# A change to a kernel

A Trainium2 kernel in raw Bass. Each change is traced through the code before it is run; then its result is given, and at the end why.

## The inputs

From the reference program:

~~~python
kernel_name = 'mk_adaln_d2_jaxref_r8_0ae4ef'
~~~

The reference program's inputs, by name, type and shape:

~~~text
L0_attn_x: float32 [4, 1024, 128]
L0_attn_Wxproj: float32 [96, 128]
L0_attn_Wdt: float32 [1, 64]
L0_attn_bdt: float32 [1]
L0_attn_Wxs: float32 [16, 128]
L0_attn_A_log: float32 [1, 16]
L0_attn_Wout: float32 [128, 16]
L0_attn_Dp: float32 [128]
L0_ffn_Wg: float32 [16, 128]
L0_ffn_W1: float32 [16, 128, 128]
L0_ffn_b1: float32 [16, 128]
L0_ffn_W2: float32 [16, 128, 128]
L0_ffn_b2: float32 [16, 128]
L0_ffn_W3: float32 [16, 128, 128]
L0_ffn_b3: float32 [16, 128]
L0_c: float32 [4, 128]
L0_wmod: float32 [128, 768]
L1_attn_Wq: float32 [128, 128]
L1_attn_Wk: float32 [128, 128]
L1_attn_Wv: float32 [128, 128]
L1_attn_Wo: float32 [128, 128]
L1_attn_rel_emb: float32 [32, 16]
L1_ffn_ln1_w: float32 [128]
L1_ffn_ln1_b: float32 [128]
L1_ffn_q_w: float32 [128, 128]
L1_ffn_q_b: float32 [128]
L1_ffn_k_w: float32 [128, 128]
L1_ffn_k_b: float32 [128]
L1_ffn_v_w: float32 [128, 128]
L1_ffn_v_b: float32 [128]
L1_ffn_o_w: float32 [128, 128]
L1_ffn_o_b: float32 [128]
L1_ffn_ln2_w: float32 [128]
L1_ffn_ln2_b: float32 [128]
L1_ffn_router_w: float32 [128, 16]
L1_ffn_fc1_w: float32 [16, 128, 512]
L1_ffn_fc1_b: float32 [16, 512]
L1_ffn_fc2_w: float32 [16, 512, 128]
L1_ffn_fc2_b: float32 [16, 128]
L1_c: float32 [4, 128]
L1_wmod: float32 [128, 768]
~~~

## The kernel

This version passes the check below. Parts that the changes do not touch are left out, as marked.

~~~python
from contextlib import ExitStack
import concourse.bass as bass
from concourse import mybir
F32 = mybir.dt.float32
BF16 = mybir.dt.bfloat16
I32 = mybir.dt.int32
ALU = mybir.AluOpType
ACT = mybir.ActivationFunctionType
AX = mybir.AxisListType
P = 128
B, L, D = 4, 1024, 128
TOK = B * L
NT = TOK // P
TB = L // P
CH = 512
NCH = TOK // CH
# ... lines 17 to 21 left out
H, HD = 16, 8
HG = 4
NG = H // HG
VA = HD + 1
NBK = 32
STRIP = 512
NEAR = 3 * P
FF = 512
CAP = 2 * (TOK // E)
KEEP = 1.0 - 0.2
NEG = -1.0e30
# ... lines 33 to 39 stand in the diff
        self.eng, self.sem, self.at, self.base = eng, sem, 0, 0
    def link(self, ins):
        ins.then_inc(self.sem, 1)
        self.at += 1
        self.eng.wait_ge(self.sem, self.base + self.at)
def col(tensor, t):
# ... lines 46 to 48 left out
def load_and_modulate(nc, k, m):
    with ExitStack() as c:
# ... lines 51 to 53 left out
        diag = c.enter_context(nc.sbuf_tensor("diag", [P, len(k.row_of), B, D], F32))
# ... lines 55 to 62 left out
        chain = nc.alloc_semaphore("mod_chain")
# ... lines 64 to 67 left out
        with nc.Block() as block:
            @block.sync
            def _(sp):
                sp.dma_start(cT[:, 0, :], m["c0T"]).then_inc(loaded, 16)
                sp.dma_start(cT[:, 1, :], m["c1T"]).then_inc(loaded, 16)
                sp.dma_start(k.cst[:], m["consts"]).then_inc(loaded, 16)
# ... lines 74 to 78 left out
            def _(act):
                act.wait_ge(loaded, 5 * 16)
                nc.scalar.activation(cS[:], cT[:], ACT.Silu).then_inc(silu_done, 1)
                for i in range(len(k.row_of)):
                    act.wait_ge(rows_ready, i + 1)
                    nc.scalar.copy(k.row[:, i, :, :].rearrange("p b d -> p (b d)"), k.ps[:, i, :]).then_inc(rows_kept, 1)
            @block.tensor
            def _(pe):
# ... lines 87 to 93 left out
                for i in range(len(k.row_of)):
                    pe.wait_ge(diag_ready, 4 * (i + 1))
                    nc.tensor.matmul(k.ps[:, i, :], k.ones[:], diag[:, i, :, :].rearrange("p b d -> p (b d)"),
                                     start=True, stop=True).then_inc(rows_ready, 1)
            @block.vector
            def _(dve):
# ... lines 100 to 109 left out
                ch.link(nc.vector.tensor_scalar(t2[:], g, -0.25, None, ALU.min))
                ch.link(nc.vector.tensor_tensor(t2[:], t2[:], t0[:], ALU.mult))
                ch.link(nc.vector.tensor_tensor(g, t1[:], t2[:], ALU.add))
                for i, (l, r) in enumerate(k.row_of):
                    for b in range(B):
# ... lines 115 to 120 stand in the diff
    return ins
def combine(nc, k, ch, mean, var, dif, var_ready):
    stats = k.stats
    me, mo, qe, qo = (stats[:, :, j] for j in (1, 4, 2, 5))
    ch.link(nc.vector.tensor_tensor(mean[:], me, mo, ALU.add))
# ... lines 126 to 135 left out
def normalise(nc, k, tag, src, dst, scale_of, shift_of, loads, measured=0):
    QT = CH // P
    SLOTS = 4
    with ExitStack() as c:
        def sb(name, shape, dt=F32):
            return c.enter_context(nc.sbuf_tensor(tag + name, shape, dt))
        mean, var, rstd, dif, shift = (sb(n, [P, NT]) for n in ("mean", "var", "rstd", "dif", "shift"))
        xn = sb("xn", [P, SLOTS, QT, D])
        var_ready, sd_ready, chain, rstd_ready, dve_xn, pool_xn, turned, kept = (
            nc.alloc_semaphore(tag + n) for n in ("var_r", "sd", "chain", "rstd", "dve_xn", "pool_xn", "turned", "kept"))
        with nc.Block() as block:
            block.sync(loads)
            @block.vector
            def _(dve):
                ch = Chain(dve, chain)
                if measured < NT:
                    ch.link(measure(nc, k, src, range(measured, NT)))
                combine(nc, k, ch, mean, var, dif, var_ready)
                scales(nc, dve, ch, var, mean, rstd, shift, sd_ready, rstd_ready)
                for i in range(NCH):
                    if i >= SLOTS:
                        dve.wait_ge(turned, i - SLOTS + 1)
                    for j in range(QT - 1):
                        t = i * QT + j
                        nc.vector.tensor_scalar(xn[:, i % SLOTS, j, :], src[:, t, :], col(mean, t), col(rstd, t),
                                                ALU.subtract, ALU.mult).then_inc(dve_xn, 1)
            @block.gpsimd
            def _(pool):
# ... lines 164 to 171 left out
            def _(act):
# ... lines 173 to 180 left out
            def _(pe):
# ... lines 182 to 192 left out
def scan_sublayer(nc, k, m):
    with ExitStack() as c:
        def sb(name, shape, dt=F32):
            return c.enter_context(nc.sbuf_tensor("ss_" + name, shape, dt))
# ... lines 197 to 205 left out
        loaded, dtw, dtw_kept, proj, chain, act_done, y_ready, aready = (
            nc.alloc_semaphore("ss_" + n) for n in
# ... lines 208 to 211 left out
        def loads(sp):
# ... lines 213 to 218 left out
        with nc.Block() as block:
            @block.tensor
            def _(pe):
# ... lines 222 to 224 left out
                for i in range(4):
                    for half in range(2):
                        for b in range(B):
                            w = wdtx[:] if i == 0 else wp[:, i - 1, :]
                            at = b * L + half * CH
# ... lines 230 to 234 left out
                for t in range(NT):
                    b, bank = t // TB, t // 4
# ... lines 237 to 242 left out
            def _(act):
# ... lines 244 to 254 left out
            def _(dve):
# ... lines 256 to 287 left out
def rank(nc, ch, v, n, before, js):
    for j in js:
# ... lines 290 to 293 left out
        if j:
            ins = nc.vector.tensor_tensor(before[:, :, 0:j, j], vj.broadcast_to([P, CT, j]), v[:, :, 0:j], ALU.is_gt)
        ins.then_inc(ch.sem, 1)
        ch.at += 1
    ch.eng.wait_ge(ch.sem, ch.base + ch.at)
def first_mixture(nc, k, m, by_distance):
    GR, PER, TOPG, TOPK, ROUTE = 4, E // 4, 2, 4, 2.5
    with ExitStack() as c:
        def sb(name, shape, dt=F32):
            return c.enter_context(nc.sbuf_tensor("gm_" + name, shape, dt))
        w1, w3, w2 = (sb(n, [P, E, D]) for n in ("w1", "w3", "w2"))
        bias, b2, wg = sb("bias", [P, 2, E]), sb("b2", [E, D]), sb("wg", [P, E])
        sg, hc = sb("sg", [P, 2, CH]), sb("hc", [P, 2, CH])
# ... lines 307 to 310 left out
        wT = sb("wT", [E, CH])
# ... lines 312 to 315 left out
        zero = sb("zero", [P, CH])
        row1 = sb("row1", [1, L], BF16)
        zero_set, cleared = nc.alloc_semaphore("gm_zero_set"), nc.alloc_semaphore("gm_cleared")
        (gate_in, loaded, logits, sig, chain, w_ready, w_turned, wT_ready, b2_done, y_begun, up, silu, prod, down,
         added, gated_step) = (
            nc.alloc_semaphore("gm_" + n) for n in
# ... lines 322 to 328 left out
        def loads(sp):
            by_distance.load(sp, m)
            sp.dma_start(wg[:], m["gate_w"]).then_inc(gate_in, 16)
            for t, name in ((w1, "w1"), (w3, "w3"), (w2, "w2"), (bias, "bias"), (b2, "b2")):
                sp.dma_start(t[:], m["ffn_" + name]).then_inc(loaded, 16)
        normalise(nc, k, "n1", k.x, k.hT, lambda b: k.mod[:, 0, CB, b:b + 1], lambda b: k.mod[:, 0, SB, b:b + 1], loads,
                  measured=NT)
        with nc.Block() as block:
# ... lines 337 to 343 stand in the diff
                             allow_slow_non_contiguous=True).then_inc(cleared, 16)
                sp.dma_start(k.rows_out[0:2 * TOK, :].rearrange("(a p q) d -> p a (q d)", p=P, q=CH // D),
# ... lines 346 to 354 stand in the diff
                    pe.wait_ge(prod, n + 1)
                    tok = bass.ds(chunk * CH, CH)
                    nc.tensor.matmul(k.ps[:, A + e % 2, :], w1[:, e, :], k.hT[:, tok], start=True, stop=True)
                    nc.tensor.matmul(k.ps[:, C + e % 2, :], w3[:, e, :], k.hT[:, tok], start=True, stop=True).then_inc(up, 1)
                def lower(n, e):
# ... lines 360 to 365 left out
                def turn_weights(chunk):
                    pe.wait_ge(w_ready, chunk + 1)
                    for j in range(CT):
                        ins = nc.tensor.transpose(k.ps[0:E, WT, j * P:(j + 1) * P],
                                                  wc[:, j, :],
                                                  k.cst[:, C_ID:C_ID + P])
# ... lines 372 to 380 left out
                for bank, tiles in ((O, range(CT)), (G, range(CT, NT))):
                    for t in tiles:
                        ins = nc.tensor.matmul(k.ps[:, bank, t * E:(t + 1) * E], k.hT[:, t * P:(t + 1) * P], wg[:], start=True, stop=True)
# ... lines 384 to 404 left out
            def _(act):
# ... lines 406 to 437 left out
            def _(dve):
# ... lines 439 to 493 left out
                links = ch.at - 2
                product(0, 0)
                def chunk_of(chunk, more):
                    n0 = chunk * E
                    if more:
                        ch.base, ch.at = (chunk + 1) * links, 2
# ... lines 500 to 504 left out
                        add(n0 + e, chunk, e)
                        if not more and e < (NT - CT) // 2:
                            dve.wait_ge(gated_step, 2 * (2 * e // CT) + 3)
                            measure(nc, k, k.x, (2 * e, 2 * e + 1))
                chunks(dve, chunk_of)
# ... lines 510 to 518 stand in the diff
                    with pool.Fori(0, L // CH) as half:
                        chunk = b * (L // CH) + half
                        tiles = bass.ds(chunk * CT, CT)
                        pool.wait_ge(added, (chunk + 1) * E + 2)
                        gate = k.row[:, 5, bass.ds(b, 1), :].broadcast_to([P, CT, D])
                        pool.wait_ge(gated_step, 2 * chunk + 1)
# ... lines 525 to 527 left out
def attention_inputs(nc, m, a, c):
    def sb(name, shape):
        return c.enter_context(nc.sbuf_tensor(a.tag + name, shape, F32))
    a.w, a.bias, a.vb = sb("w", [P, 3, D]), sb("bias", [P, 2]), sb("vb", [P, D])
    a.w_in = nc.alloc_semaphore(a.tag + "w_in")
    a.loads = [nc.alloc_semaphore(a.tag + f"loads{g}") for g in range(NG)]
    def loads(sp):
        sp.dma_start(a.w[:], m[a.tag + "w"]).then_inc(a.w_in, 16)
        sp.dma_start(a.bias[:], m[a.tag + "bias"]).then_inc(a.w_in, 16)
        sp.dma_start(a.vb[:], m[a.tag + "vb"].broadcast_to([P, D])).then_inc(a.w_in, 16)
        if a.causal:
            sp.dma_start(a.ob[:].rearrange("p b d -> p (b d)"), m["ca_ob"].broadcast_to([P, D])).then_inc(a.w_in, 16)
    return loads
def projection(nc, k, a):
    tag = a.tag + "pr_"
    SLOTS = 3
    FLIPS = H * NEAR // CH
    w, bias = a.w, a.bias
    half = SLOTS * 2 * CH
    full, rest = (a.low[:, x:x + half].rearrange("p (s o n) -> p s o n", s=SLOTS, o=2) for x in (0, half))
    parts = a.ring[:].rearrange("p r n -> p (r n)")[:, 0:2 * 2 * 3 * L // 2].bitcast(BF16).rearrange(
# ... lines 549 to 552 left out
    whole, part1, rest1, part2, rest2 = (
        [nc.alloc_semaphore(tag + f"{n}{o}") for o in "qk"] for n in ("whole", "part1_", "rest1_", "part2_", "rest2_"))
    scale = (HD ** -0.5, 1.0)
    PER = L // CH
    def flips(i):
        return range(i * FLIPS // NCH, (i + 1) * FLIPS // NCH)
    def part(o, n, i):
# ... lines 560 to 575 left out
    def tensor(pe):
        pe.wait_ge(loaded, (4 if a.causal else 3) * 16)
# ... lines 578 to 602 left out
    def first_rest(eng, o, i):
# ... lines 604 to 607 left out
        eng.tensor_tensor(rest[:, s, o, :], full[:, s, o, :], part(o, 0, i), ALU.subtract).then_inc(rest1[o], 1)
    def third_part(eng, o, i):
        s = i % SLOTS
        eng.wait_ge(part2[o], i + 1)
        eng.tensor_tensor(part(o, 2, i), rest[:, s, o, :], part(o, 1, i), ALU.subtract).then_inc(rest2[o], 1)
    def scalar(act):
        for i in range(NCH + 1):
            for o in range(2):
                if i < NCH:
# ... lines 617 to 620 left out
                    nc.scalar.copy(part(o, 0, i), full[:, s, o, :]).then_inc(part1[o], 1)
                if i:
                    s = (i - 1) % SLOTS
                    act.wait_ge(rest1[o], i)
                    nc.scalar.copy(part(o, 1, i - 1), rest[:, s, o, :]).then_inc(part2[o], 1)
            if not a.causal and i < NCH:
                for f in flips(i):
                    act.wait_ge(flipped, f + 1)
                    nc.scalar.copy(near[:, f * CH:(f + 1) * CH], k.ps[:, 6 + f % 2, :]).then_inc(near_kept, 1)
        for s in range(2):
            act.wait_ge(stored[s], B // 2 * 6 * 16)
    def gpsimd(pool):
# ... lines 633 to 641 left out
        if not a.causal:
            pool.wait_ge(near_kept, FLIPS)
    def vector(dve):
        nc.vector.memset(a.v[:, :, :, HD:VA], 1.0).then_inc(ones_set, 1)
        dve.wait_ge(loaded, (4 if a.causal else 3) * 16)
        for i in range(NCH + 1):
# ... lines 648 to 656 left out
            if i < NCH:
                dve.wait_ge(v_done, i + 1)
                out = a.v[:, 4 * i:4 * i + 4, :, 0:HD]
                src = k.ps[:, 4 + i % 2, :].rearrange("p (t h d) -> p t h d", h=H, d=HD)
                row = a.vb[:].rearrange("p (t h d) -> p t h d", t=1, d=HD).broadcast_to([P, 4, H, HD])
                nc.vector.tensor_tensor(out, src, row, ALU.add).then_inc(v_kept, 1)
            if i:
                third_part(nc.vector, 0, i - 1)
    first = Core()
# ... lines 666 to 682 stand in the diff
    causal, tag = a.causal, a.tag + "at_"
    RING = 16
    LAG = 2
    NV = 1 if causal else 3
    NBANK = 3
    AHEAD = 0.17
    GAP = 3
    def pieces():
        order = ([0, 1, 2, 3, 4, 5, 6, 7],) * 2 if causal else ([1, 5, 2, 6, 0, 7, 3, 4], [3, 0, 6, 1, 5, 2, 7, 4])
        out = []
        for half in range(2):
            for i in order[half]:
                q0, q1 = half * CH, (half + 1) * CH
                if causal:
                    q0 = max(q0, i * P)
                if q0 < q1:
                    out.append((i, half, q0, q1))
        return out
# ... lines 701 to 707 stand in the diff
        i, half, q0, q1 = PIECES[n]
        lo, hi = max(q0, (i - 1) * P), min(q1, (i + 2) * P)
        return (lo, hi) if lo < hi and not causal else None
    def segments(n):
        i, half, q0, q1 = PIECES[n]
        if causal:
            return [(0, q0, q1)]
        cuts = [(2, q0, min(q1, (i - 1) * P)), (0, max(q0, (i - 1) * P), min(q1, (i + 2) * P)), (1, max(q0, (i + 2) * P), q1)]
        return [s for s in cuts if s[1] < s[2]]
    def value_parts(n):
        segs = segments(n)
        if len(segs) == 1 and segs[0][2] - segs[0][1] > P:
            var, s0, s1 = segs[0]
            mid = s0 + (s1 - s0) // P // 2 * P
# ... lines 722 to 735 stand in the diff
        for n, x in enumerate(ends):
# ... lines 737 to 743 stand in the diff
        return out
    NEARS = [n for n in range(NP_) if near(n)]
    with ExitStack() as c:
        def sb(name, shape, dt=F32):
            return c.enter_context(nc.sbuf_tensor(tag + name, shape, dt))
# ... lines 749 to 755 stand in the diff
        vs = a.low[:, 0:2 * NV * TB * HG * 32].rearrange("p (s v t h d) -> p s v t h d", s=2, v=NV, t=TB, h=HG)
        few = a.low[:, 0:(B - 1) * P].rearrange("p (b q) -> p b q", b=B - 1)
        osb = sb("osb", [P, L])
# ... lines 759 to 767 stand in the diff
            return 64 * (j % 2), j // 2
        def unit(b, g):
            return b * NG + g
        def after(b, g):
            return (b, g + 1) if g < NG - 1 else (b + 1, 0)
        def before(b, g):
            return (b, g - 1) if g else (b - 1, NG - 1)
        def units(eng, one):
            one(0, 0)
            with eng.Fori(0, B - 1) as b:
                for g in range(1, NG):
                    one(b, g)
                one(b + 1, 0)
            for g in range(1, NG):
                one(B - 1, g)
        def is_first(b, g):
            return isinstance(b, int) and b == 0 and g == 0
        def is_last(b, g):
            return isinstance(b, int) and b == B - 1 and g == NG - 1
        def bank_of(g, t):
            return (g * NB_ + t) % NBANK
        def bank_free(g, t):
            if t >= NBANK:
                return t - NBANK + 1
            last = (g - 1) % NG
            return max(x + 1 - NB_ for x in range(NB_) if bank_of(last, x) == bank_of(g, t) and x + 1 - NB_ <= 0)
        first = projection(nc, k, a)
        with nc.Block() as block:
            @block.sync
            def _(sp):
                first.sync(sp)
                def largest(b, g):
                    sp.wait_ge(a_read, (unit(b, g) + 1) * NA_)
                    for j in range(HG):
                        base, pair = place(j)
                        sp.dma_start(qop[base + ROWS:base + ROWS + 1, g, pair, :],
                                     negm[j * TB:(j + 1) * TB, :]).then_inc(mrow[g], 16)
                def store(b, g):
                    u = unit(b, g)
                    sp.wait_ge(o_copied, 2 * (u + 1))
                    for j in range(HG):
                        sp.dma_start(a.o[b, g * HG + j, :, :], osb[32 * j:32 * j + VA, :]).then_inc(stored, 16)
                def invert():
                    sp.wait_ge(pv_done, (unit(B - 1, NG - 2) + 1) * NP_)
                    sp.wait_ge(stored, unit(B - 1, 0) * HG * 16)
# ... lines 813 to 817 left out
                def step(b, g):
                    far = after(*after(b, g))
                    if not (isinstance(far[0], int) and far[0] == B):
                        if not is_first(b, g):
                            sp.wait_ge(pv_done, unit(b, g) * NP_ - LAG)
                        load_operands(sp, k, a, *far)
# ... lines 824 to 831 left out
                sp.wait_ge(stored, B * NG * HG * 16)
                sp.wait_ge(few_out, (B - 1) * 16)
            @block.tensor
            def _(pe):
                first.tensor(pe)
                def top_turn(b, g, n):
                    turn = unit(b, g) * NA_ + n
                    slot = A_BANK + 2 * ((g * NA_ + n) % 2)
                    if n == 0:
# ... lines 841 to 880 stand in the diff
                    u = unit(b, g)
                    parts = value_parts(n)
                    if part == 0:
                        if n == 0:
                            pe.wait_ge(vs_ready, u + 1)
                        if n == first_of[half] and not (is_first(b, g) and half == 0):
                            pe.wait_ge(o_copied, 2 * u + half)
                        pe.wait_ge(exped, u * NB_ + (n + 1) * HG)
                        if n in NEARS:
                            pe.wait_ge(scaled, u * len(NEARS) + NEARS.index(n) + 1)
                    for x, (var, s0, s1) in enumerate(parts[part]):
                        for j in range(HG):
                            ins = nc.tensor.matmul(k.ps[32 * j:32 * j + 32, O_BANK, s0 - half * CH:s1 - half * CH],
                                                   vs[:, g % 2, var, i, j, :], ring[:, (n % (RING // HG)) * HG + j, s0 - q0:s1 - q0],
                                                   start=(n == first_of[half] and part == 0 and x == 0),
                                                   stop=(n == last_of[half] and x == len(parts[part]) - 1 and (part == 1 or not parts[1])),
                                                   skip_group_check=True)
                    if part == 1 or not parts[1]:
                        ins.then_inc(pv_done, 1)
                TOPS = plan_tops()
                def run(b, g):
                    for n in range(NP_):
                        if n >= LAG:
# ... lines 904 to 920 stand in the diff
                    top_turn(0, 1, n)
                units(pe, run)
                for n in range(NP_ - LAG, NP_):
                    for part in range(2):
                        if value_parts(n)[part]:
                            value_turn(B - 1, NG - 1, n, part)
            @block.vector
            def _(dve):
                first.vector(dve)
                def tops(b, g):
                    for n in range(NA_):
                        turn = unit(b, g) * NA_ + n
                        slot = A_BANK + 2 * ((g * NA_ + n) % 2)
                        dve.wait_ge(a_filled, turn + 1)
                        if n == NA_ - 1:
                            if not is_first(b, g):
# ... lines 937 to 947 stand in the diff
            @block.scalar
            def _(act):
                first.scalar(act)
                def copy_out(b, g, half):
                    u = unit(b, g)
                    if half == 0 and not is_first(b, g):
                        act.wait_ge(stored, u * HG * 16)
                    act.wait_ge(pv_done, u * NP_ + last_of[half] + 1)
                    nc.scalar.copy(osb[:, half * CH:(half + 1) * CH], k.ps[:, O_BANK, :]).then_inc(o_copied, 1)
                def exps(b, g):
                    u = unit(b, g)
                    for t in range(NB_):
                        n = t // HG
                        i, half, q0, q1 = PIECES[n]
                        if t == LAG * HG and not is_first(b, g):
# ... lines 963 to 969 stand in the diff
                                             ACT.Exp).then_inc(exped, 1)
                units(act, exps)
                copy_out(B - 1, NG - 1, 1)
            @block.gpsimd
            def _(pool):
                first.gpsimd(pool)
                def values(b, g):
                    s = g % 2
                    src = a.v[:, bass.ds(b * TB, TB), g * HG:(g + 1) * HG, :]
                    ins = nc.gpsimd.tensor_copy(vs[:, s, 0, :, :, 0:VA], src)
                    if not causal:
                        for var, f in ((1, a.left), (2, a.right)):
                            by = f[:, g * HG:(g + 1) * HG].unsqueeze(1).unsqueeze(3).broadcast_to([P, TB, HG, VA])
                            ins = nc.gpsimd.tensor_tensor(vs[:, s, var, :, :, 0:VA], src, by, ALU.mult)
                    ins.then_inc(vs_ready, 1)
                def next_values(b, g):
                    if is_last(b, g):
                        return
                    if not is_first(b, g):
                        pool.wait_ge(pv_done, unit(b, g) * NP_)
                    values(*after(b, g))
                def bias(b, g):
                    u = unit(b, g)
                    for n in NEARS:
                        i, half, q0, q1 = PIECES[n]
# ... lines 995 to 997 left out
                        for j in range(HG):
                            pool.wait_ge(exped, u * NB_ + n * HG + j + 1)
                            w = ring[:, (n * HG + j) % RING, lo - q0:hi - q0]
                            ins = nc.gpsimd.tensor_tensor(w, w, a.near[:, g * HG + j, lo - (i - 1) * P:hi - (i - 1) * P], ALU.mult)
                        ins.then_inc(scaled, 1)
# ... lines 1003 to 1005 left out
                units(pool, next_values if causal else bias)
def weight_sums(a, b):
    return bass.AP(a.o.tensor, b * H * VA * L + HD * L, [[VA * L, H], [P, L // P], [1, P]])
def join_heads(nc, k, m, a, dst, before):
    tag = a.tag + "jo_"
    with ExitStack() as c:
# ... lines 1012 to 1018 left out
        with nc.Block() as block:
            @block.sync
            def _(sp):
                def load_num(b):
                    sp.dma_start(num[:, b, :], bass.AP(a.o.tensor, b * H * VA * L, [[VA * L, H], [L, HD], [1, L]])).then_inc(loaded[b], 16)
                def load_den(b):
                    sp.dma_start(den[:, b, :], bass.AP(a.o.tensor, b * H * VA * L + HD * L, [[VA * L, H], [0, HD], [1, L]])).then_inc(loaded[b], 16)
                sp.dma_start(few[:], weight_sums(a, B - 1)).then_inc(few_in, 16)
                sp.dma_start(wo[:], m[a.tag + "wo"].unsqueeze(1).broadcast_to([P, B, D])).then_inc(wo_in, 16)
# ... lines 1028 to 1037 left out
            def _(dve):
# ... lines 1039 to 1054 left out
            def _(pool):
# ... lines 1056 to 1059 left out
            def _(pe):
# ... lines 1061 to 1071 left out
class BiasByDistance:
    def __init__(self, nc, k, c):
        def sb(name, shape):
            return c.enter_context(nc.sbuf_tensor("rb_" + name, shape, F32))
        self.nc, self.k = nc, k
        self.near, self.left, self.right = sb("near", [P, H, NEAR]), sb("left", [P, H]), sb("right", [P, H])
        self.rel, self.top, self.strip = sb("rel", [NBK, H]), sb("top", [H, 1]), sb("strip", [H, STRIP])
        self.rel_in, self.picked, self.top_ready, self.strip_ready, self.strip_out, self.spread = (
            nc.alloc_semaphore("rb_" + n) for n in ("rel_in", "picked", "top", "strip_r", "strip_out", "spread"))
# ... lines 1081 to 1097 left out
    def largest(self, dve, bank):
        dve.wait_ge(self.picked, 1)
        self.nc.vector.tensor_reduce(self.top[:], self.k.ps[0:H, bank, :], AX.X, ALU.max, negate=True).then_inc(self.top_ready, 1)
    def exps(self, act, bank):
        act.wait_ge(self.top_ready, 1)
        self.nc.scalar.activation(self.strip[:], self.k.ps[0:H, bank, :], ACT.Exp, bias=self.top[:]).then_inc(self.strip_ready, 1)
def biased_attention(nc, k, m, by_distance):
    a = Core()
    a.tag, a.causal = "ba_", False
    a.near, a.left, a.right = by_distance.near, by_distance.left, by_distance.right
    with ExitStack() as c0:
        loads = attention_inputs(nc, m, a, c0)
        normalise(nc, k, "n2", k.x, k.hT, lambda b: k.mod[:, 1, CA, b:b + 1], lambda b: k.mod[:, 1, SA, b:b + 1], loads,
                  measured=NT - CT)
        with ExitStack() as c:
            def sb(name, shape, dt=F32):
                return c.enter_context(nc.sbuf_tensor("ba_" + name, shape, dt))
# ... lines 1115 to 1118 left out
def modulate(nc, k, tag, src, dst, row_scale, row_shift, loads):
    with ExitStack() as c:
        def sb(name, shape, dt=F32):
            return c.enter_context(nc.sbuf_tensor(tag + name, shape, dt))
        mean, var, rstd, dif, shift = (sb(n, [P, NT]) for n in ("mean", "var", "rstd", "dif", "shift"))
        var_ready, sd_ready, chain, rstd_ready, dve_plain, scaled, last_scaled = (
            nc.alloc_semaphore(tag + n) for n in ("var_r", "sd", "chain", "rstd", "dve_plain", "scaled", "last_scaled"))
# ... lines 1126 to 1129 left out
        with nc.Block() as block:
            block.sync(loads)
            @block.vector
            def _(dve):
# ... lines 1134 to 1136 left out
                for b in range(B - 1):
# ... lines 1138 to 1140 left out
                    dve.wait_ge(dve_plain, (b + 1) * TB // 2)
                    dve.wait_ge(act_plain[b], 1)
                    to_rows(nc.vector, b, ALU.mult, row_scale).then_inc(scaled, 1)
                    dve.wait_ge(scaled, b + 1)
                    to_rows(nc.vector, b, ALU.add, row_shift)
            @block.gpsimd
            def _(pool):
# ... lines 1148 to 1152 left out
            def _(act):
# ... lines 1154 to 1161 left out
def route(nc, k, m, r):
    with ExitStack() as c:
        def sb(name, shape, dt=F32):
            return c.enter_context(nc.sbuf_tensor("ro_" + name, shape, dt))
        wr, trash, ids = r.wr, r.trash, r.ids
        mean, var, rstd, dif, shift = (sb(n, [P, NT]) for n in ("mean", "var", "rstd", "dif", "shift"))
        var_ready, sd_ready, rstd_ready, dve_plain, act_plain = (
            nc.alloc_semaphore("ro_" + n) for n in ("var_r", "sd", "rstd", "dve_plain", "act_plain"))
        lg, ex, l2, c1, slot, slots = (sb(n, [P, NT, E]) for n in ("lg", "ex", "l2", "c1", "slot", "slots"))
# ... lines 1171 to 1177 left out
        row = sb("row", [P, 2, NT])
        onesb = sb("onesb", [P, P], BF16)
        loaded = r.route_in
        logits, e_ready, chain, ch_ready, counts, turned, moved = (
            nc.alloc_semaphore("ro_" + n) for n in
# ... lines 1183 to 1190 left out
        with nc.Block() as block:
            block.sync(r.loads)
            @block.tensor
            def _(pe):
                def turn(i):
# ... lines 1196 to 1218 left out
            def _(act):
# ... lines 1220 to 1239 left out
            def _(pool):
                pool.wait_ge(loaded, 48)
                for i in range(2):
                    nc.gpsimd.tensor_copy(r.xt[:, i, :, D:D + 1].bitcast(I32), ids[:, i, :].unsqueeze(2)).then_inc(ids_set, 1)
# ... lines 1244 to 1249 left out
            def _(dve):
# ... lines 1251 to 1278 left out
                for i in range(2):
# ... lines 1280 to 1301 left out
                    vec.tensor_copy(r.to[:, i, :], row[:, i, :]).then_inc(to_ready, 1)
# ... lines 1303 to 1317 left out
def experts(nc, k, m, r):
    QT, FB = CAP // P, FF // P
    with ExitStack() as c:
        def sb(name, shape, dt=F32):
            return c.enter_context(nc.sbuf_tensor("ex_" + name, shape, dt))
# ... lines 1323 to 1330 left out
        turned, xT_ready, up, act_done, down, eo_ready = (
            nc.alloc_semaphore("ex_" + n) for n in
# ... lines 1333 to 1336 left out
        first, both, gated, summed, x_plain, ids_kept, x_stored = (
            nc.alloc_semaphore("ex_" + n) for n in ("first", "both", "gated", "summed", "x_plain", "ids_kept", "x_stored"))
        chain = nc.alloc_semaphore("ex_chain")
        with nc.Block() as block:
            @block.gpsimd
            def _(pool):
# ... lines 1343 to 1348 left out
                for n in range(NCH):
# ... lines 1350 to 1352 left out
                    nc.gpsimd.tensor_tensor(y, y, k.row[:, 2, b:b + 1, :].broadcast_to([P, 4, D]), ALU.mult).then_inc(gated, 1)
            @block.sync
            def _(sp):
                def rows(e, s):
# ... lines 1357 to 1391 left out
            def _(pe):
                def turn(e, s, n):
# ... lines 1394 to 1436 left out
            def _(act):
# ... lines 1438 to 1457 left out
            def _(dve):
                for b in range(B):
                    h = r.hidden[:, b * TB:(b + 1) * TB, :]
                    xs = k.x[:, b * TB:(b + 1) * TB, :]
                    nc.vector.tensor_tensor(h, h, k.row[:, 2, b:b + 1, :].broadcast_to([P, TB, D]), ALU.mult).then_inc(chain, 1)
# ... lines 1463 to 1465 left out
                def turned_in(e, s, n):
# ... lines 1467 to 1470 left out
                    nc.vector.tensor_copy(to[:, bass.ds(e, 1), :, :].rearrange("p a q b -> p (a q) b"), xi[:, s, :, D:D + 1].bitcast(I32)).then_inc(ids_kept, 1)
                    dve.wait_ge(ids_kept, e + 1)
                    nc.vector.tensor_scalar(xT[:, s, :], k.ps[:, s, :], r.ln2[:, 0:1], r.ln2[:, 1:2], ALU.mult, ALU.add).then_inc(xT_ready, 1)
                def out(e, s, n):
# ... lines 1475 to 1477 left out
                    row = b2[:, bass.ds(e, 1), :].broadcast_to([P, QT, D])
                    nc.vector.tensor_tensor(eo[:, s, :, :], k.ps[:, 6 + s, :].rearrange("p (q d) -> p q d", d=D), row, ALU.add).then_inc(eo_ready, 1)
                def pair(i):
# ... lines 1481 to 1507 left out
def causal_sublayer(nc, k, m):
    a = Core()
    a.tag, a.causal = "ca_", True
    r = Core()
    with ExitStack() as c:
        def sb(name, shape, dt=F32):
            return c.enter_context(nc.sbuf_tensor("cs_" + name, shape, dt))
# ... lines 1515 to 1524 left out
        with nc.Block() as block:
            @block.sync
            def _(sp):
# ... lines 1528 to 1534 left out
        join_heads(nc, k, m, a, h, lambda wo: nc.vector.tensor_tensor(h[:], h[:], a.ob[:].broadcast_to([P, NT, D]), ALU.add))
        r.hidden = h
        r.xt = sb("xt", [P, 2, NT, D + 1])
        r.to = sb("to", [P, 2, NT], I32)
        r.sent = nc.alloc_semaphore("cs_sent")
        r.g = sb("g", [P, 2, NT])
        r.wr, r.trash, r.ids = sb("wr", [P, E]), sb("trash", [P, 2, NT]), sb("ids", [P, 2, NT], I32)
# ... lines 1542 to 1545 left out
        def route_loads(sp):
# ... lines 1547 to 1550 left out
            sp.dma_start(r.b2[:], m["fc2_b"].broadcast_to([P, E, D])).then_inc(r.consts_in, 16)
# ... lines 1552 to 1554 left out
        r.loads = route_loads
        route(nc, k, m, r)
        experts(nc, k, m, r)
def program(nc, m):
    with ExitStack() as c:
        def sb(name, shape, dt=F32):
            return c.enter_context(nc.sbuf_tensor(name, shape, dt))
        k = Core()
        k.ps = c.enter_context(nc.psum_tensor("ps", [P, 8, CH], F32))
        k.x = sb("x_tok", [P, NT, D])
        k.hT = sb("hT", [P, TOK])
        k.cst = sb("cst", [P, C_W])
        k.cstb = sb("cstb", [P, C_FIRST], BF16)
        k.ones = sb("ones", [P, P])
# ... lines 1569 to 1576 stand in the diff
        k.o_dram = nc.dram_tensor("head_sums", (B, H, VA, L), F32).ap()
        k.strip_dram = nc.dram_tensor("bias_strip", (H, STRIP), F32).ap()
        k.rows_in = nc.dram_tensor("expert_rows_in", (E * CAP + 2 * TOK, D + 1), F32).ap()
        k.rows_out = nc.dram_tensor("expert_rows_out", (2 * TOK + E * CAP, D), F32).ap()
        load_and_modulate(nc, k, m)
        scan_sublayer(nc, k, m)
# ... lines 1583 to 1589 left out
def constants():
    import numpy as np
    a = np.zeros((P, C_W), np.float32)
    i = np.arange(P)
    a[i, C_ID + i] = 1.0
    a[i, C_FLIP + P - 1 - i] = 1.0
# ... lines 1596 to 1601 stand in the diff
    rel = 255 - np.arange(STRIP)
    bucket = (np.abs(rel)[:, None] >= edges[None, :]).sum(1) + 16 * (rel > 0)
    a[bucket, C_OH + np.arange(STRIP)] = 1.0
    return a
def layouts(i):
    import numpy as np
# ... lines 1608 to 1668 left out
~~~

## The check

Each version is built for the chip and then run in the instruction-level simulator with its race detector on. The run must end, and the outputs must be finite and agree with the reference within bounds. A version can fail by a data race, a semaphore race, a deadlock, NaN or inf, wrong values, a read of memory that it has not written, or a refusal by the build. The simulator fills memory that was never written with NaN and refuses most reads of bytes that still belong to an earlier tile.

## Change 1, to the kernel above

~~~diff
--- before.py
+++ after.py
@@ -33,7 +33,8 @@
 C_ID, C_TRI, C_MA, C_MB = 0, 128, 256, 384
 C_FIRST, C_SLOT, C_OH = 512, 528, 544
 C_FLIP = C_OH + STRIP
-C_W = C_FLIP + P
+C_HALF = C_FLIP + P
+C_W = C_HALF + 6 * P
 SA, CA, GA, SB, CB, GB = range(6)
 class Chain:
     def __init__(self, eng, sem):
@@ -115,6 +116,7 @@
                         nc.vector.tensor_scalar(diag[:, i, b, :], k.cst[:, C_ID:C_ID + D], k.mod[:, l, r, b:b + 1],
                                                 None, ALU.mult).then_inc(diag_ready, 1)
                 nc.vector.tensor_copy(k.cstb[:], k.cst[:, 0:C_FIRST])
+                nc.vector.tensor_copy(k.half[:].rearrange("p a x n -> p (a x n)"), k.cst[:, C_HALF:C_W])
 def measure(nc, k, src, tiles):
     for t in tiles:
         ins = nc.vector.bn_stats(k.stats[:, t, :], src[:, t, :])
@@ -337,7 +339,7 @@
             @block.sync
             def _(sp):
                 by_distance.spread_out(sp)
-                sp.wait_ge(zero_set, 4)
+                sp.wait_ge(zero_set, 2)
                 sp.dma_start(k.rows_in[0:E * CAP, 0:D].rearrange("(p a) d -> p a d", p=P),
                              zero[:, 0:D].unsqueeze(1).broadcast_to([P, E * CAP // P, D])).then_inc(cleared, 16)
                 sp.dma_start(k.rows_in[0:E * CAP, D:D + 1].bitcast(I32).rearrange("(p a) b -> p (a b)", p=P), m["unused_rows"],
@@ -346,9 +348,9 @@
                              zero[:].unsqueeze(1).broadcast_to([P, 2 * TOK // (P * CH // D), CH])).then_inc(cleared, 16)
                 for base in range(2):
                     last = 64 * base + ROWS
-                    for g in range(NG):
-                        sp.dma_start(k.kop[last:last + 1, g, base::2, :], row1[:].unsqueeze(1).broadcast_to([1, 2, L])).then_inc(cleared, 16)
-                sp.wait_ge(cleared, (3 + 2 * NG) * 16)
+                    sp.dma_start(k.kop[last:last + 1, :, :, :].rearrange("p g a n -> p (g a) n"),
+                                 row1[:].unsqueeze(1).broadcast_to([1, 2 * NG, L])).then_inc(cleared, 16)
+                sp.wait_ge(cleared, (3 + 2) * 16)
             @block.tensor
             def _(pe):
                 def upper(n, e, chunk):
@@ -510,9 +512,6 @@
             @block.gpsimd
             def _(pool):
                 nc.gpsimd.memset(zero[:], 0.0).then_inc(zero_set, 1)
-                nc.gpsimd.memset(k.kop[:].rearrange("p g a n -> p (g a n)").bitcast(I32), 0).then_inc(zero_set, 1)
-                nc.gpsimd.memset(k.qop[:].rearrange("p g a n -> p (g a n)").bitcast(I32), 0).then_inc(zero_set, 1)
-                nc.gpsimd.memset(k.row0[:], 0.0)
                 nc.gpsimd.memset(row1[:], 1.0).then_inc(zero_set, 1)
                 pool.sem_inc(gated_step, 1)
                 with pool.Fori(0, B) as b:
@@ -666,17 +665,15 @@
     first.sync, first.tensor, first.scalar, first.gpsimd, first.vector = sync, tensor, scalar, gpsimd, vector
     return first
 ROWS = 6 * HD
-NLOAD = 14 * 16
+NLOAD = 12 * 16
 def load_operands(sp, k, a, b, g):
     for base in range(2):
-        last = 64 * base + ROWS
-        sp.dma_start(k.qop[last:last + 1, g, :, :], k.row0[:].unsqueeze(1).broadcast_to([1, 2, L])).then_inc(a.loads[g], 16)
         for o in range(2):
             row = 64 * base
             for n in (3, 2, 1):
                 start = a.qk[o, g * HG + base, 3 - n if o == 0 else 0, :, bass.ds(b * L, L)]
                 rows = bass.AP(start.tensor, start.offset, [[TOK, n * HD], [2 * 3 * HD * TOK, 2], [1, L]])
-                slot = k.qop[row:row + n * HD, g, :, :] if o == 0 else k.kop[row:row + n * HD, g, base::2, :]
+                slot = (k.qop, k.kop)[o][row:row + n * HD, g, :, :]
                 sp.dma_start(slot, rows).then_inc(a.loads[g], 16)
                 row += n * HD
 def attend(nc, k, a):
@@ -701,7 +698,7 @@
     PIECES = pieces()
     NP_ = len(PIECES)
     NB_ = NP_ * HG
-    NA_ = HG * TB + 1
+    NPAIR = HG // 2
     last_of = {half: max(n for n, p in enumerate(PIECES) if p[1] == half) for half in range(2)}
     first_of = {half: min(n for n, p in enumerate(PIECES) if p[1] == half) for half in range(2)}
     def near(n):
@@ -722,14 +719,17 @@
             segs = [(var, s0, mid), (var, mid, s1)]
         return segs[:(len(segs) + 1) // 2], segs[(len(segs) + 1) // 2:]
     TILES = [0, 7, 1, 6, 2, 5, 3, 4]
-    def top_of(n):
-        return n // TB, TILES[n % TB]
-    def top_keys(n):
-        return (top_of(n)[1] + 1) * P if causal else L
+    def top_keys(i):
+        return (i + 1) * P if causal else L
+    TURNS = [(pair, i, k0, min(top_keys(i), k0 + CH)) for pair in range(NPAIR) for i in TILES
+             for k0 in range(0, top_keys(i), CH)]
+    NT_ = len(TURNS)
+    NA_ = NT_ + 1
+    NQ_ = NP_ * NPAIR
     def plan_tops():
-        a = [top_keys(n) + 64 for n in range(NA_ - 1)]
-        b = [p[3] - p[2] + 64 for p in PIECES for _ in range(HG)]
-        ends = [sum(a[:n + 1]) / sum(a) - AHEAD for n in range(NA_ - 1)]
+        a = [2 * (k1 - k0) + 150 for pair, i, k0, k1 in TURNS]
+        b = [p[3] - p[2] + 64 for p in PIECES for _ in range(NPAIR)]
+        ends = [sum(a[:n + 1]) / sum(a) - AHEAD for n in range(NT_)]
         out = [[] for _ in b]
         def turn_at(x):
             return min(t for t in range(len(b)) if sum(b[:t + 1]) >= x * sum(b) - 1e-6)
@@ -737,7 +737,7 @@
             if x > 0:
                 out[turn_at(x)].append((0, n))
         last = turn_at(ends[-1]) + GAP
-        out[last].append((0, NA_ - 1))
+        out[last].append((0, NT_))
         for n, x in enumerate(ends):
             if x <= 0:
                 out[max(last, turn_at(1 + x))].append((1, n))
@@ -749,7 +749,7 @@
         def sem(name):
             return nc.alloc_semaphore(tag + name)
         qop, kop, loads = k.qop, k.kop, a.loads
-        top = sb("top", [P, HG * TB])
+        top = sb("top", [P, 2, HG, TB])
         negm = sb("negm", [HG * TB, P], BF16)
         ring = a.ring = sb("ring", [P, RING, CH])
         a.low = sb("low", [P, 2 * 3 * TB * HG * 32])
@@ -759,9 +759,9 @@
         mrow = [sem(f"mrow{g}") for g in range(NG)]
         stored = sem("stored")
         few_in, few_out, inverted = (sem(n) for n in ("few_in", "few_out", "inverted"))
-        (a_filled, a_read, b_filled, exped, scaled, pv_done, o_copied,
+        (a_filled, a_read, joined, b_filled, exped, scaled, pv_done, o_copied,
          vs_zero, vs_ready) = (sem(n) for n in
-                               ("a_filled", "a_read", "b_filled", "exped", "scaled",
+                               ("a_filled", "a_read", "joined", "b_filled", "exped", "scaled",
                                 "pv_done", "o_copied", "vs_zero", "vs_ready"))
         A_BANK, B_BANK, O_BANK = 0, 4, 7
         def place(j):
@@ -841,40 +841,44 @@
                         pe.wait_ge(loads[g], (b + 1) * NLOAD)
                     if not (isinstance(turn, int) and turn < 2):
                         pe.wait_ge(a_read, turn - 1)
-                    if n == NA_ - 1:
-                        pe.wait_ge(a_read, turn)
-                        nc.tensor.transpose(k.ps[0:HG * TB, slot, 0:P], top[:], k.cst[:, C_ID:C_ID + P]).then_inc(a_filled, 1)
+                    if n == NT_:
+                        pe.wait_ge(joined, unit(b, g) + 1)
+                        nc.tensor.transpose(k.ps[0:HG * TB, slot, 0:P], top[:, 0, :, :].rearrange("p j i -> p (j i)"),
+                                            k.cst[:, C_ID:C_ID + P]).then_inc(a_filled, 1)
                         return
-                    j, i = top_of(n)
-                    pair = j // 2
-                    keys = top_keys(n)
-                    for half in range(2):
-                        k0, k1 = half * CH, min(keys, (half + 1) * CH)
-                        if k0 >= k1:
-                            continue
-                        diag = causal and k0 <= i * P < k1
-                        ins = nc.tensor.matmul(k.ps[:, slot + half, 0:k1 - k0], qop[:, g, pair, i * P:(i + 1) * P],
-                                               kop[:, g, j, k0:k1], start=True, stop=not diag)
-                        if diag:
-                            ins = nc.tensor.matmul(k.ps[:, slot + half, i * P - k0:(i + 1) * P - k0], k.cstb[:, C_ID:C_ID + P],
-                                                   k.cstb[:, C_MA:C_MA + P], start=False, stop=True)
+                    pair, i, k0, k1 = TURNS[n]
+                    diag = causal and k0 <= i * P < k1
+                    for x in range(2):
+                        rows = slice(64 * x, 64 * x + ROWS)
+                        ins = nc.tensor.matmul(k.ps[:, slot + x, 0:k1 - k0], qop[rows, g, pair, i * P:(i + 1) * P],
+                                               kop[rows, g, pair, k0:k1], start=True, stop=not diag)
+                    if diag:
+                        ins = add_mask(slot, i * P - k0, 1)
                     ins.then_inc(a_filled, 1)
-                def score_turn(b, g, t):
-                    n, j = t // HG, t % HG
+                def add_mask(bank, at, which):
+                    for part in range(2):
+                        for x in range(2):
+                            rows = slice(64 * x, 64 * x + 64)
+                            ins = nc.tensor.matmul(k.ps[:, bank[x] if isinstance(bank, tuple) else bank + x, at:at + P],
+                                                   k.half[rows, part, 0, :], k.half[rows, part, which, :],
+                                                   start=False, stop=part == 1)
+                    return ins
+                def score_pair(b, g, n, pair):
                     i, half, q0, q1 = PIECES[n]
-                    pair = j // 2
                     u = unit(b, g)
+                    t = n * HG + 2 * pair
                     if t == 0:
                         pe.wait_ge(mrow[g], (b + 1) * HG * 16)
-                    if not is_first(b, g) or t >= NBANK:
-                        pe.wait_ge(exped, u * NB_ + bank_free(g, t))
-                    bank = B_BANK + bank_of(g, t)
+                    if not is_first(b, g) or t + 1 >= NBANK:
+                        pe.wait_ge(exped, u * NB_ + bank_free(g, t + 1))
+                    bank = (B_BANK + bank_of(g, t), B_BANK + bank_of(g, t + 1))
                     diag = causal and q0 == i * P
-                    ins = nc.tensor.matmul(k.ps[:, bank, 0:q1 - q0], kop[:, g, j, i * P:(i + 1) * P],
-                                           qop[:, g, pair, q0:q1], start=True, stop=not diag)
+                    for x in range(2):
+                        rows = slice(64 * x, 64 * x + ROWS + 1)
+                        ins = nc.tensor.matmul(k.ps[:, bank[x], 0:q1 - q0], kop[rows, g, pair, i * P:(i + 1) * P],
+                                               qop[rows, g, pair, q0:q1], start=True, stop=not diag)
                     if diag:
-                        ins = nc.tensor.matmul(k.ps[:, bank, 0:P], k.cstb[:, C_ID:C_ID + P], k.cstb[:, C_MB:C_MB + P],
-                                               start=False, stop=True)
+                        ins = add_mask(bank, 0, 2)
                     ins.then_inc(b_filled, 1)
                 def value_turn(b, g, n, part):
                     i, half, q0, q1 = PIECES[n]
@@ -904,17 +908,16 @@
                             owner, vn = (b, g), n - LAG
                         else:
                             owner, vn = None if is_first(b, g) else before(b, g), NP_ - LAG + n
-                        for j in range(HG):
-                            t = n * HG + j
-                            score_turn(b, g, t)
-                            for far, x in TOPS[t]:
+                        for pair in range(NPAIR):
+                            score_pair(b, g, n, pair)
+                            for far, x in TOPS[n * NPAIR + pair]:
                                 of = after(*after(b, g)) if far else after(b, g)
                                 if not (isinstance(of[0], int) and of[0] == B):
                                     top_turn(*of, x)
-                            if owner and j == 1:
-                                value_turn(*owner, vn, 0)
-                            if owner and j == 3 and value_parts(vn)[1]:
-                                value_turn(*owner, vn, 1)
+                        if owner:
+                            for part in range(2):
+                                if value_parts(vn)[part]:
+                                    value_turn(*owner, vn, part)
                 for n in range(NA_):
                     top_turn(0, 0, n)
                 for n in sorted(x for turns in TOPS for far, x in turns if far):
@@ -937,11 +940,15 @@
                                 pb, pg = before(b, g)
                                 dve.wait_ge(mrow[pg], (pb + 1) * HG * 16)
                             nc.vector.tensor_scalar(negm[:], k.ps[0:HG * TB, slot, 0:P], -1.0, None, ALU.mult).then_inc(a_read, 1)
-                        else:
-                            keys = top_keys(n)
-                            src = k.ps[:, slot:slot + 2, :].rearrange("p a n -> p (a n)")[:, 0:keys]
-                            j, i = top_of(n)
-                            nc.vector.tensor_reduce(top[:, j * TB + i:j * TB + i + 1], src, AX.X, ALU.max).then_inc(a_read, 1)
+                            continue
+                        pair, i, k0, k1 = TURNS[n]
+                        nc.vector.tensor_reduce(top[:, k0 // CH, 2 * pair:2 * pair + 2, i], k.ps[:, slot:slot + 2, 0:k1 - k0],
+                                                AX.X, ALU.max).then_inc(a_read, 1)
+                        if n == NT_ - 1:
+                            i0 = CH // P if causal else 0
+                            dve.wait_ge(a_read, turn + 1)
+                            nc.vector.tensor_tensor(top[:, 0, :, i0:TB], top[:, 0, :, i0:TB], top[:, 1, :, i0:TB],
+                                                    ALU.max).then_inc(joined, 1)
                 units(dve, tops)
                 dve.wait_ge(few_in, (B - 1) * 16)
                 nc.vector.reciprocal(few, few).then_inc(inverted, 1)
@@ -963,7 +970,8 @@
                             copy_out(*before(b, g), 1)
                         if t == (last_of[0] + 1 + LAG) * HG:
                             copy_out(b, g, 0)
-                        act.wait_ge(b_filled, u * NB_ + t + 1)
+                        if t % 2 == 0:
+                            act.wait_ge(b_filled, u * NQ_ + t // 2 + 1)
                         if t % HG == 0 and (n >= RING // HG or not is_first(b, g)):
                             act.wait_ge(pv_done, u * NP_ + n + 1 - RING // HG)
                         nc.scalar.activation(ring[:, t % RING, 0:q1 - q0], k.ps[:, B_BANK + bank_of(g, t), 0:q1 - q0],
@@ -1569,8 +1577,8 @@
         k.stats = sb("stats", [P, NT, 6])
         k.mod = sb("mod", [P, 2, 6, B])
         k.qop = sb("qop", [P, NG, 2, L], BF16)
-        k.kop = sb("kop", [P, NG, HG, L], BF16)
-        k.row0 = sb("row0", [1, L], BF16)
+        k.kop = sb("kop", [P, NG, 2, L], BF16)
+        k.half = sb("half", [P, 2, 3, P], BF16)
         k.row_of = [(0, GA), (1, GA), (1, GB), (1, CB), (1, SB), (0, GB)]
         k.row = sb("row", [P, len(k.row_of), B, D])
         k.qk_dram = nc.dram_tensor("qk_parts", (2, H, 3, HD, TOK), BF16).ap()
@@ -1596,6 +1604,12 @@
     a[:, C_TRI:C_TRI + P] = i[:, None] <= i[None, :]
     a[:, C_MA:C_MA + P] = np.where(i[None, :] > i[:, None], NEG, 0.0)
     a[:, C_MB:C_MB + P] = np.where(i[None, :] < i[:, None], NEG, 0.0)
+    half = a[:, C_HALF:C_W].reshape(P, 2, 3, P)
+    for part in range(2):
+        for base in range(2):
+            rows = slice(64 * part, 64 * part + 64)
+            for x, at in enumerate((C_ID, C_MA, C_MB)):
+                half[64 * base:64 * base + 64, part, x] = a[rows, at:at + P]
     a[:, C_FIRST:C_FIRST + E] = E - np.arange(E)
     a[:, C_SLOT:C_SLOT + E] = CAP * np.arange(E)
     edges = np.array([1, 2, 3, 4, 5, 6, 7, 11, 15, 21, 30, 44, 62, 90, 128])
~~~

### Trace

1. Hunks in order.
- Constants: `C_HALF` starts after `C_FLIP + P`, and `C_W` grows by `6 * P`.
- `load_and_modulate`: a vector copy fills `k.half` from `k.cst`.
- `first_mixture`, sync: `zero_set` target goes 4 to 2, the eight `kop` ones-row DMAs become two, and the `cleared` target becomes 5*16.
- `first_mixture`, pool: the memsets of `kop`, `qop` and `row0` go.
- `load_operands`: the `row0` DMA goes, `NLOAD` goes 14*16 to 12*16, and `kop` is indexed by pair.
- `attend` planning: `TURNS`, `NT_`, `NA_`, `NPAIR`, `NQ_`, with `TOPS` now per pair.
- Buffers and semaphores: `top` becomes [P, 2, HG, TB], and `joined` is new.
- PE: `top_turn` uses 48-row operands, `add_mask` uses half-height masks, and `score_turn` becomes `score_pair` over two banks with one `b_filled` increment.
- `run`: value turns move after both pairs.
- DVE: a paired reduce, then a join.
- ACT: waits `b_filled` once per two exps.
- `program`/`constants`: `kop` shrinks, `half` is added, and its table is filled.

2. Does the constants table reach `k.half` correctly? `a[:, C_HALF:C_W].reshape(P, 2, 3, P)` only splits the contiguous last axis, so NumPy yields a view and the assignments land in `a`. Row 64*base+r at `part` holds row 64*part+r of identity, MA and MB. For either row half x, summing the two parts of `add_mask` gives identity times the full mask. The copy reads `k.cst`, already read by the preceding `k.cstb` copy in the same function. The layout agrees on both sides.

3. Counts after the removed memsets. `zero_set` now has increments from `zero` and `row1`, total 2, and the wait is 2. `cleared` gets three row DMAs plus two ones-row DMAs, total 5. `kop[last:last+1]` viewed as [1, 8, L] matches `2 * NG` = 8. The counts balance.

4. Are unwritten rows now read? Loads write 24+16+8 = 48 rows from 64*base for both q and k. `top_turn` reads `slice(64 * x, 64 * x + ROWS)`, rows 0-47 and 64-111, all loaded. `score_pair` reads one more row, 48 or 112: `kop` holds ones there, and `qop` has `negm` written by `largest`, awaited through `mrow[g]`. These matmuls never read rows 49-63, so the deleted zero fills leave nothing exposed here. `NLOAD` is 2 bases * 2 operands * 3 = 12 DMAs, as stated.

5. Do row tiles collide in PSUM? The Trainium skill's page on PSUM says that two TensorE writes from different row tiles into one bank at once collide. In `top_turn`, x=0 goes to `slot` and x=1 to `slot + 1`. `add_mask` sends x to the same `bank + x`, for both parts, so each bank keeps one row tile within a turn. Within a pair the banks are distinct as well.

6. A-side counts. Without causality `TURNS` has 2 pairs * 8 tiles * 2 key chunks = 32, so `NA_` = 33. With causality it has 2*(4+8) = 24, so `NA_` = 25. Turn n waits `a_read` at turn-1, so the reader of the slot two turns earlier is finished. 4*33 and 4*25 are both even, so slot parity survives the wrap from g=3 to g=0. The reduce takes [P, 2, w] into [P, 2]. The join waits `a_read` at turn+1, covering every reduce, and the transpose waits `joined`. The next unit's first reduce waits an `a_filled` count that includes that transpose. In the causal case `top[:, 1, :, 0:4]` is unwritten, and `i0` = 4 skips it. This side holds.

7. `b_filled` counts. A unit has `NQ_` = 16*2 = 32 pairs, and exp t waits u*32 + t//2 + 1, at even t. Exp 62 waits u*32+32, the last pair, which serves 63 too. Correct.

8. Is each B bank free before `score_pair` writes it? The only wait for this is `pe.wait_ge(exped, u * NB_ + bank_free(g, t + 1))`, where the former code waited separately with `bank_free(g, t)` for each t. For t >= 2, `bank_free(g, t+1)` = t-1: exps 0..t-2 are done. Bank of t+1 was last used by t-2, bank of t by t-3. Both are covered, for example t=30 waits 29, covering exps 27 and 28.

9. Does the larger index also give the stronger bound at t=0? Take the non-causal attention: `NP_` = 16, `NB_` = 64. For g=1, bank_of(1,1) = 65%3 = 2. In the last unit (g=0), the greatest x < 64 with x%3=2 is 62, giving 63-64 = -1. Element t=0 sits in bank 64%3 = 1, last user x=61, needing -2. Covered.

10. Now g=0, b>=1. `bank_of` uses g, not u, so numbering restarts. bank_of(0,0)=0 and bank_of(0,1)=1. Last unit is g=3: bank_of(3,x) = (192+x)%3 = x%3.
- For t+1=1: greatest x with x%3=1 is 61, so `bank_free(0, 1)` = 62-64 = -2.
- For t=0: x=63 has 63%3=0, so bank 0 needs 64-64 = 0.
The pair waits `exped` >= u*64-2, which proves exps only up to 61 of the preceding unit. Its first matmul writes bank 4+0 = 4, which exp 63 of the preceding unit reads. The maximum of the two bounds is 0, and the code takes -2.

11. Could another wait supply exp 63? Before t=0, PE waits `mrow[g]`, which `largest` raises after `a_read`, a DVE count with no exp in it. The preceding unit's last value turn, in n=15, is for piece 13 and waits `exped` at 14*4 = 56. Pieces 14 and 15 are valued in the next `run`, after `score_pair(b, g, 0, 0)` and the following pair, so any `pv_done` that implies exp 63 is itself behind this write on PE's queue. Top turns wait on `a_read`, `joined` and `loads`. Lines 824 to 831 of sync are left out, but a sync wait that PE depends on before t=0 could not rest on those later value turns. No printed edge orders exp 63 before the write.

12. Is the overlap reachable? Pair (62,63) is issued when exps through 60 are done. The next pair may go when exp 61 is done, while exps 62 and 63 still have to run in order on ACT. PE then writes bank 4 with start=True before or during exp 63's read of it. This arises first at b=1, g=0, and recurs for b=2 and 3. On overlap, the PSUM page describes a collision between a TensorE write and a ScalarE read; even without overlap the scores of t=63 are replaced.

13. Causal case: `NB_` = 48, 4*48%3 = 0, so the restart is invisible: bank_of(0,1) is last used by x=46, giving -1, and t=0 needs x=45, -2. Only the first, biased attention has the gap.

14. Value turns after both pairs: exp of piece n needs pv of piece n-4, issued in run n-2, so ring slots cannot stall PE. `TOPS` stays in range: 0.83 of 32 turns plus `GAP` is below 32, and the causal last index is 18+3 = 21 < 24.

15. Weighing: masks, tops, loads and counts hold. The unordered write to PSUM bank 4 against exp 63 at every wrap to g=0 exists whatever the timing and should be reported by the race detector. Wrong values would be the consequence if it went unreported. The forecast is a data race in the biased attention.

Verdict before the run: it fails with a data race (chance of passing: 4 in 100).

### Result

The version failed with a data race.

~~~text
PsumBankConflict: PSUM bank conflict (core 0): PE WRITE(ps) and the earlier PE WRITE(ps) both use PSUM bank 4, partitions 0-31, and nothing orders them: the earlier instruction is PE instruction #2213 and engine PE is only synchronized with PE instructions through #2209. PSUM collision: two Tensor Engine matmuls from different row tiles (stationary operands at SBUF partitions 64 and 0, tiling mode 64x128) write the same PSUM bank quadrant (partitions 0-127 and 0-127) without ordering. The PE array runs different row tiles of one tiling mode concurrently; on trn2 this is NRT error 1004 (PSUM_COLLISION) at 4 or more fp32 columns per matmul and silently wrong sums at 1-2 columns.
Prior Instruction I-5297 :  PE Matmult out=[dt.float32@ps_set+2048:[[4096, 128], [1, 512]]] in=[dt.bfloat16@qop_set+531968:[[8192, 49], [1, 512]], dt.bfloat16@kop_set+531968:[[8192, 49], [1, 128]]] start_tensor_calc=True stop_tensor_calc=True tile_size=(64, 128) tile_position=(64, 0)  update:S[ba_at_b_filled]++1
Current Instruction I-5324 :  PE Matmult wait:S[ba_at_exped]>=R[PE_tmp_5321] out=[dt.float32@ps_set+2048:[[4096, 128], [1, 512]]] in=[dt.bfloat16@qop_set:[[8192, 49], [1, 512]], dt.bfloat16@kop_set+128:[[8192, 49], [1, 128]]] start_tensor_calc=True stop_tensor_calc=True tile_size=(64, 128) tile_position=(0, 0) 
~~~

## Trying a fix

Step 10 found it. I-5297 (row tile 64) wrote score 63 of unit g=3, I-5324 (row tile 0) score 0 of g=0, both bank 4. Waiting at -2 synchronizes PE through #2209, not #2213. The pair needs the larger of both `bank_free` bounds, here 0.

~~~diff
--- before.py
+++ after.py
@@ -871,5 +871,5 @@
                         pe.wait_ge(mrow[g], (b + 1) * HG * 16)
                     if not is_first(b, g) or t + 1 >= NBANK:
-                        pe.wait_ge(exped, u * NB_ + bank_free(g, t + 1))
+                        pe.wait_ge(exped, u * NB_ + max(bank_free(g, t), bank_free(g, t + 1)))
                     bank = (B_BANK + bank_of(g, t), B_BANK + bank_of(g, t + 1))
                     diag = causal and q0 == i * P
~~~

At t=0 of g=0, PE now waits for exp 63 of the preceding unit, which itself waits for the last `b_filled`, so both the earlier write and its read are ordered. No deadlock follows: that exp's ring slot needs 12 value turns, all issued by run 13. Other pairs already use the larger bound. The main risk is a second fault in the causal attention, which this failure hid. Chance of passing: 88 in 100.

The patched version passed the check.

The pass confirms the larger target, though the patched version was not run on a chip. It cures the fault and adds no surplus order: bank 4 needs exp 63 there, and the only overlap given up is that unsafe start. In the forecast, "which itself waits for the last `b_filled`" is inexact: that wait stands before exp 62, and exp 63 follows it in order on ACT. No other printed line of the patched version calls `bank_free`.

## Why change 1 failed

The rule is the one on the Trainium skill's PSUM page, repeated in the message: different row tiles may not write one bank at the same time. Before the change each element waited with its own `bank_free(g, t)`, and the matmuls took the full operand height, so the B-side scores were not split into row tiles.

A run on a chip could go wrong: the PSUM page gives error 1004 for a TensorE write and a ScalarE read, such as exp 63's, that overlap in one bank and quadrant, and bank 4 could also lose scores that exp 63 has not read (not run).

The trace in hindsight. Step 10 decided it. The missing wait and the bank are the real ones. The consequence named first, in steps 12 and 15, was PE's write against exp 63's ScalarE read; the message reports PE against PE. Step 5 tested row tiles "within a turn" and did not carry the question across turns. The result settles step 11's doubt about the left-out sync lines: none of them supplied the order. The patched version passed with the layouts, masks and counts of steps 2 to 7 unchanged.

To carry over. When two per-element bank waits are merged into one, wait for the larger bound, and compute both at the wrap where bank numbering restarts, since the later element's bound may be the smaller there. With split row tiles, check bank reuse across turns for PE against PE as well as against the reader.
